# A change to a kernel

A Trainium2 kernel in Tile for eight cores. Each change is traced through the code before it is run; then its result is given, and at the end why.

## The inputs

From the reference program:

~~~python
kernel_name = 'mk_macaron_d1_jaxref_r8_e11100'
~~~

The reference program's inputs, by name, type and shape, before any split over the cores:

~~~text
L0_attn_x: bfloat16 [8, 256, 256]
L0_attn_Wq: bfloat16 [256, 2048]
L0_attn_bq: bfloat16 [2048]
L0_attn_Wk: bfloat16 [256, 2048]
L0_attn_bk: bfloat16 [2048]
L0_attn_Wv: bfloat16 [256, 2048]
L0_attn_bv: bfloat16 [2048]
L0_attn_Wo: bfloat16 [2048, 256]
L0_attn_bo: bfloat16 [256]
L0_ffn_router: bfloat16 [256, 8]
L0_ffn_w_up_gate: bfloat16 [8, 256, 352]
L0_ffn_w_down: bfloat16 [8, 176, 256]
L0_ffn_shared_w_up_gate: bfloat16 [256, 1408]
L0_ffn_shared_w_down: bfloat16 [704, 256]
~~~

## The kernel

This version passes the check below.

~~~python
import concourse.bass as bass
import concourse.tile as tile
from concourse import mybir
BF = mybir.dt.bfloat16
HF = mybir.dt.float16
F32 = mybir.dt.float32
ALU = mybir.AluOpType
AF = mybir.ActivationFunctionType
AX = mybir.AxisListType
NH = 16
SCALE = 1.0 / (128.0 ** 0.5)
CAP = 640.0
GROUP = [list(range(8))]
N_CORES = 8
def input_shard_spec():
    return {"L0_attn_x": (("core_a", "core_b", "hbm"), None, None)}
def kernel(tc: tile.TileContext, ins: dict, outs: list) -> None:
    nc = tc.nc
    V, S, G, T = nc.vector, nc.scalar, nc.gpsimd, nc.tensor
    out = outs[0]
    ET = mybir.EngineType
    def after(ins_, dep):
        tc.add_manual_dep(ins_.ins, dep.ins.name, mybir.DependencyInfo(mybir.DependencyClass.Sync, mybir.DependencyReason.DATA), reason="issue order")
    with (
        tc.tile_pool(name="const", bufs=1) as cp,
        tc.tile_pool(name="wts", bufs=1) as wp,
        tc.tile_pool(name="act", bufs=1) as ap_,
        tc.tile_pool(name="rot", bufs=3) as rp,
        tc.tile_pool(name="small", bufs=2) as sp,
        tc.tile_pool(name="pmm", bufs=5, space=bass.MemoryType.PSUM) as pmm,
        tc.tile_pool(name="pacc", bufs=1, space=bass.MemoryType.PSUM) as pacc,
        tc.tile_pool(name="ptr", bufs=2, space=bass.MemoryType.PSUM) as ptr,
        tc.manual_schedule(engines={ET.PE, ET.DVE, ET.Activation, ET.Pool, ET.SP}),
    ):
        xb = ap_.tile([128, 2, 256], BF, name="xb")
        nc.sync.dma_start(out=xb[:], in_=ins["L0_attn_x"][0].rearrange("(a p) d -> p a d", p=128))
        rt = wp.tile([128, 2, 8], BF, name="rt")
        nc.scalar.dma_start(out=rt[:], in_=ins["L0_ffn_router"].rearrange("(k p) e -> p k e", p=128))
        sgu = wp.tile([128, 2, 1408], BF, name="sgu")
        nc.sync.dma_start(out=sgu[:], in_=ins["L0_ffn_shared_w_up_gate"].rearrange("(k p) f -> p k f", p=128))
        mgu = [wp.tile([128, 8, 352], BF, name=f"mgu{k}") for k in range(2)]
        for k in range(2):
            nc.sync.dma_start(
                out=mgu[k][:], in_=ins["L0_ffn_w_up_gate"][:, k * 128 : (k + 1) * 128, :].rearrange("e p f -> p e f")
            )
        swdh = wp.tile([128, 256], BF, name="swdh")
        nc.scalar.dma_start(out=swdh[64:128, :], in_=ins["L0_ffn_shared_w_down"][640:704])
        S.preload_act_table(AF.Silu)
        swd = wp.tile([128, 5, 256], BF, name="swd")
        nc.sync.dma_start(out=swd[:], in_=ins["L0_ffn_shared_w_down"][0:640].rearrange("(k p) d -> p k d", p=128))
        mwd = wp.tile([128, 11, 256], BF, name="mwd")
        nc.sync.dma_start(out=mwd[:], in_=ins["L0_ffn_w_down"].rearrange("e i d -> (e i) d").rearrange("(p k) d -> p k d", k=11))
        mg = wp.tile([128, 2, 2, 1408], BF, name="mg")
        sh = wp.tile([128, 2, 2, 64], BF, name="sh")
        warm = cp.tile([128, 512], BF, name="warm")
        V.memset(warm[:], 0.0)
        onesm = cp.tile([128, 128], BF, name="onesm")
        G.memset(onesm[:], 1.0)
        ident = cp.tile([128, 128], HF, name="ident")
        G.affine_select(out=ident[:], in_=onesm[:], pattern=[[-1, 128]], compare_op=ALU.is_equal, fill=0.0, base=0, channel_multiplier=1)
        nhalf = cp.tile([128, 2], F32, name="nhalf")
        G.memset(nhalf[:], -0.5)
        upper = cp.tile([128, 128], BF, name="upper")
        G.affine_select(out=upper[:], in_=onesm[:], pattern=[[1, 128]], compare_op=ALU.is_gt, fill=0.0, base=0, channel_multiplier=-1)
        tri = cp.tile([128, 8], BF, name="tri")
        G.affine_select(out=tri[:], in_=onesm[:, 0:8], pattern=[[1, 8]], compare_op=ALU.is_gt, fill=0.0, base=0, channel_multiplier=-1)
        every_c = [cp.tile([128, 16], BF, name=f"every{i}") for i in range(2)]
        mine_c = [cp.tile([1, 16], BF, name=f"mine{i}") for i in range(2)]
        for i in range(2):
            G.memset(every_c[i][:], 0.0)
            G.memset(mine_c[i][:], 0.0)
        H = ap_.tile([128, 17, 256], HF, name="H")
        def late_consts():
            G.memset(swdh[0:64, :], 0.0)
            G.memset(H[0:64, 16, :], 0.0)
            G.tensor_copy(out=identb[:], in_=ident[:])
            G.affine_select(out=cmask[:], in_=warm[:, 0:128], pattern=[[-1, 128]], compare_op=ALU.is_ge, fill=-1.0e30, base=0, channel_multiplier=1)
        identb = cp.tile([128, 128], BF, name="identb")
        cmask = cp.tile([128, 128], BF, name="cmask")
        pid = V.partition_id()
        rmask = cp.tile([128, 128], BF, name="rmask")
        V.tensor_copy(out=rmask[:], in_=tri[:, bass.ds(pid, 1)].to_broadcast([128, 128]))
        def warm_up(n, dst=None):
            if dst is None:
                dst = pacc.tile([128, 512], F32, name="py")[:]
            for _ in range(n):
                T.matmul(dst, lhsT=warm[:, 0:128], rhs=warm[:], start=True, stop=True)
        warm_up(9)
        class Exchange:
            def __init__(self, outs, sems):
                self.outs = outs
                self.cm = tc.collective(replica_groups=GROUP, shared_outs=[o[:] for o in outs], sems=sems)
                self.cc = self.cm.__enter__()
            def send(self, i, dst, src, pat):
                inc = self.cc.remote_dma_broadcast_einops(dst, src, remote_sem=self.cc.sems[i], repeat=pat)
                return lambda: self.cc.wait_inc(self.cc.sems[i], inc, acquire=[self.outs[i][:]])
            def close(self):
                self.cm.__exit__(None, None, None)
        class LN:
            def __init__(self, x):
                self.x = x
                self.st = sp.tile([128, 2, 6], F32, name="st")
                self.mv = sp.tile([128, 2, 2], F32, name="mv")
                self.rs = sp.tile([128, 2], F32, name="rs")
                self.hi = ap_.tile([128, 2, 256], HF, name="hi")
                self.hT = ap_.tile([128, 2, 256], HF, name="hT")
            def stats(self, a):
                V.bn_stats(out=self.st[:, a, :], in_=self.x[:, a, :])
                V.bn_aggr(out=self.mv[:, a, :], in_=self.st[:, a, :])
            def rstd(self, a0, a1):
                V.tensor_scalar_add(self.rs[:, a0:a1], self.mv[:, a0:a1, 1], 1e-5)
                G.tensor_tensor(out=self.rs[:, a0:a1], in0=self.rs[:, a0:a1], in1=nhalf[:, a0:a1], op=ALU.pow)
            def norm(self, a, out, eng=V):
                eng.tensor_scalar(out=out, in0=self.x[:, a, :], scalar1=self.mv[:, a, 0:1], scalar2=self.rs[:, a : a + 1], op0=ALU.subtract, op1=ALU.mult)
            def hi_(self, a):
                self.norm(a, self.hi[:, a, :])
            def tr(self, a, eng, src=None, dst=None):
                src, dst = src or self.hi, dst or self.hT
                pt = ptr.tile([128, 2, 128], HF, name="pt")
                for k in range(2):
                    T.transpose(out=pt[:, k, :], in_=src[:, a, k * 128 : (k + 1) * 128], identity=ident[:])
                o = dst[:, :, a * 128 : (a + 1) * 128]
                if eng is V:
                    V.tensor_copy(out=o, in_=pt[:])
                else:
                    S.copy(out=o, in_=pt[:])
        def groups(n):
            sh_ = [("s", j) for j in range(5)] + [("h", 0)]
            mo_ = [("m", j) for j in range(11)]
            return [t[i : i + n] for t in (sh_, mo_) for i in range(0, len(t), n)]
        class FFN:
            def __init__(self, idx, ln):
                self.i, self.ln = idx, ln
                self.lo = ap_.tile([128, 2, 256], HF, name="lo")
                self.lT = ap_.tile([128, 2, 256], HF, name="lT")
                self.xf = ap_.tile([128, 2, 256], F32, name="xf")
                self.lg = sp.tile([128, 2, 8], F32, name="lg")
                self.top = sp.tile([128, 2, 8], F32, name="top")
                self.nav = sp.tile([128, 2], F32, name="nav")
                self.th = sp.tile([128, 2, 8], F32, name="th")
                self.sel = sp.tile([128, 2, 8], BF, name="sel")
                self.w = sp.tile([128, 2, 8], F32, name="w")
                self.wx = sp.tile([128, 2, 8, 16], HF, name="wx")
                self.rep = ap_.tile([128, 256], HF, name="rep")
                self.pp = {}
                self.py = {}
            def lo_(self, a, eng=V):
                self.ln.norm(a, self.xf[:, a, :], eng)
                eng.tensor_tensor(out=self.lo[:, a, :], in0=self.xf[:, a, :], in1=self.ln.hi[:, a, :], op=ALU.subtract)
            def lo_tr(self, a, eng):
                self.ln.tr(a, eng, self.lo, self.lT)
            def router(self, a):
                sl = slice(a * 128, (a + 1) * 128)
                pl = ptr.tile([128, 8], F32, name="pt")
                n = 0
                for src in (self.ln.hT, self.lT):
                    for k in range(2):
                        T.matmul(pl[:], lhsT=src[:, k, sl], rhs=rt[:, k, :], start=(n == 0), stop=(n == 3))
                        n += 1
                self.pl = pl
            def select(self, a):
                lg, top = self.lg[:, a, :], self.top[:, a, :]
                V.tensor_copy(out=lg, in_=self.pl[:])
                V.max(out=top, in_=lg)
                V.tensor_scalar(out=self.sel[:, a, :], in0=lg, scalar1=top[:, 1:2], scalar2=None, op0=ALU.is_ge)
            def nav_(self):
                V.tensor_tensor(out=self.nav[:], in0=self.top[:, :, 0], in1=self.top[:, :, 1], op=ALU.add)
                V.tensor_scalar_mul(self.nav[:], self.nav[:], -0.5)
            def counts(self):
                pc = ptr.tile([128, 8], F32, name="pt")
                for a in range(2):
                    T.matmul(pc[:], lhsT=onesm[:], rhs=self.sel[:, a, :], start=(a == 0), stop=(a == 1))
                return V.tensor_copy(out=mine_c[self.i][0:1, 0:8], in_=pc[0:1, :])
            def send(self, ex):
                i = self.i
                ex.send(0, every_c[i][0:8, :], mine_c[i][:], "R p f -> S (R p) f")()
                ex.close()
            def weights(self):
                for a in range(2):
                    S.activation(out=self.th[:, a, :], in_=self.lg[:, a, :], func=AF.Tanh, bias=self.nav[:, a : a + 1])
            def weights2(self):
                V.tensor_scalar(out=self.th[:], in0=self.th[:], scalar1=0.5, scalar2=0.5, op0=ALU.mult, op1=ALU.add)
                V.tensor_tensor(out=self.w[:], in0=self.th[:], in1=self.sel[:], op=ALU.mult)
            def replicate(self):
                pos = ptr.tile([128, 2, 8], F32, name="pt")
                ev = every_c[self.i][:, 0:8]
                T.matmul(pos[:, 0, :], lhsT=upper[:], rhs=self.sel[:, 0, :], start=True, stop=False)
                T.matmul(pos[:, 0, :], lhsT=rmask[:], rhs=ev, start=False, stop=True)
                T.matmul(pos[:, 1, :], lhsT=onesm[:], rhs=self.sel[:, 0, :], start=True, stop=False)
                T.matmul(pos[:, 1, :], lhsT=upper[:], rhs=self.sel[:, 1, :], start=False, stop=False)
                T.matmul(pos[:, 1, :], lhsT=rmask[:], rhs=ev, start=False, stop=True)
                for a in range(2):
                    V.scalar_tensor_tensor(
                        out=self.wx[:, a], in0=pos[:, a, :].unsqueeze(2).to_broadcast([128, 8, 16]), scalar=CAP,
                        in1=self.w[:, a, :].unsqueeze(2).to_broadcast([128, 8, 16]), op0=ALU.is_lt, op1=ALU.mult,
                    )
            def replicate2(self):
                prep = ptr.tile([128, 256], HF, name="pt")
                for a in range(2):
                    T.transpose(out=prep[:, a * 128 : (a + 1) * 128], in_=self.wx[:, a].rearrange("p e q -> p (e q)"), identity=ident[:])
                V.tensor_copy(out=self.rep[:], in_=prep[:])
            def lhs(self, kind, j, g, k):
                if kind == "s":
                    return sgu[:, k, g * 704 + j * 128 : g * 704 + (j + 1) * 128]
                if kind == "h":
                    return sh[:, k].rearrange("p g f -> p (g f)")
                return mg[:, k, g, :].rearrange("p (q k) -> p q k", k=11)[:, :, j]
            def up_mm(self, grp, sl, idle=0):
                n = sl.stop - sl.start
                pg = pmm.tile([128, len(grp), n], F32, name="ps")
                pu = pmm.tile([128, len(grp), n], F32, name="ps")
                warm_up(idle, pg[:].rearrange("p i t -> p (i t)"))
                for g, p in ((0, pg), (1, pu)):
                    for i, (kind, j) in enumerate(grp):
                        if kind == "h" and g == 1:
                            continue
                        for k in range(2):
                            T.matmul(p[:, i, :], lhsT=self.lhs(kind, j, g, k), rhs=self.ln.hT[:, k, sl], start=(k == 0), stop=(k == 1))
                self.pp[grp[0], sl.start] = (pg, pu)
            def up_act(self, grp, sl):
                n = sl.stop - sl.start
                pg, pu = self.pp.pop((grp[0], sl.start))
                sg = rp.tile([128, len(grp), n], F32, name="sg")
                kind, j = grp[0]
                m = len(grp) - (grp[-1][0] == "h")
                b = j + (11 if kind == "s" else 0)
                S.activation(out=sg[:, 0:m, :], in_=pg[:, 0:m, :], func=AF.Silu)
                if m < len(grp):
                    S.activation(out=sg[64:128, m, :], in_=pg[0:64, m, :], func=AF.Silu)
                V.tensor_tensor(out=H[:, b : b + m, sl], in0=pu[:, 0:m, :], in1=sg[:, 0:m, :], op=ALU.mult)
                if m < len(grp):
                    V.tensor_tensor(out=H[64:128, 16, sl], in0=pg[64:128, m, :], in1=sg[64:128, m, :], op=ALU.mult)
            def up(self, grp, sl):
                self.up_mm(grp, sl)
                self.up_act(grp, sl)
            def scale(self, grp, sl):
                i, n = grp[0][1], len(grp)
                V.tensor_tensor(
                    out=H[:, i : i + n, sl], in0=H[:, i : i + n, sl],
                    in1=self.rep[:, sl].unsqueeze(1).to_broadcast([128, n, sl.stop - sl.start]), op=ALU.mult,
                )
            def down(self, a, ks):
                if a not in self.py:
                    self.py[a] = (pacc if a == 0 else pmm).tile([128, 256], F32, name="py" if a == 0 else "ps")
                for i in ks:
                    rhs = mwd[:, i, :] if i < 11 else (swd[:, i - 11, :] if i < 16 else swdh[:])
                    T.matmul(self.py[a][:], lhsT=H[:, i, a * 128 : (a + 1) * 128], rhs=rhs, start=(i == 11), stop=(i == 10))
            def resid(self, a, xout):
                V.scalar_tensor_tensor(out=xout, in0=self.py[a][:], scalar=0.5, in1=self.ln.x[:, a, :], op0=ALU.mult, op1=ALU.add)
        SHK, MOK = list(range(11, 17)), list(range(11))
        G2, G4 = groups(2), groups(4)
        ALL, A0, A1 = slice(0, 256), slice(0, 128), slice(128, 256)
        ex1 = Exchange([every_c[0]], 1)
        ln1 = LN(xb)
        f1 = FFN(0, ln1)
        for a in range(2):
            ln1.stats(a)
            ln1.rstd(a, a + 1)
        late_consts()
        G.tensor_copy(out=sh[:], in_=sgu[:].rearrange("p k (g f) -> p k g f", g=2)[:, :, :, 640:704])
        for a in range(2):
            ln1.hi_(a)
        ln1.tr(0, V)
        ln1.tr(1, S)
        f1.lo_(0)
        f1.lo_(1)
        f1.up(G2[0], ALL)
        f1.lo_tr(0, V)
        f1.lo_tr(1, S)
        f1.router(0)
        f1.select(0)
        f1.router(1)
        f1.select(1)
        f1.nav_()
        f1.up_mm(G2[1], ALL)
        mg0 = mg[:, 0].rearrange("p g (e f) -> p g e f", e=8), mgu[0][:].rearrange("p e (g f) -> p g e f", g=2)
        S.copy(out=mg0[0][:, 0], in_=mg0[1][:, 0])
        G.tensor_copy(out=mg0[0][:, 1], in_=mg0[1][:, 1])
        m1 = f1.counts()
        f1.weights()
        f1.send(ex1)
        ex2 = Exchange([every_c[1]], 1)
        f1.up_mm(G2[2], ALL)
        warm_up(1)
        wq = wp.tile([128, 2, 2048], BF, name="wq")
        wk = wp.tile([128, 2, 2048], BF, name="wk")
        wv = wp.tile([128, 2, 2048], BF, name="wv")
        bias48 = wp.tile([48, 128], BF, name="bias48")
        wo = wp.tile([128, 16, 256], BF, name="wo")
        for i, n in enumerate(("L0_attn_bq", "L0_attn_bk", "L0_attn_bv")):
            d = nc.sync.dma_start(out=bias48[i * 16 : (i + 1) * 16, :], in_=ins[n].rearrange("(h d) -> h d", h=16))
            after(d, m1)
        bo1 = wp.tile([1, 256], BF, name="bo1")
        nc.sync.dma_start(out=bo1[:], in_=ins["L0_attn_bo"].rearrange("(o d) -> o d", o=1))
        nc.sync.dma_start(out=wo[:], in_=ins["L0_attn_Wo"].rearrange("(h p) d -> p h d", p=128))
        nc.sync.dma_start(out=wv[:], in_=ins["L0_attn_Wv"].rearrange("(k p) f -> p k f", p=128))
        nc.sync.dma_start(out=wq[:], in_=ins["L0_attn_Wq"].rearrange("(k p) f -> p k f", p=128))
        nc.sync.dma_start(out=wk[:], in_=ins["L0_attn_Wk"].rearrange("(k p) f -> p k f", p=128))
        def mg_copy(k):
            V.tensor_copy(out=mg[:, k].rearrange("p g (e f) -> p g e f", e=8), in_=mgu[k][:].rearrange("p e (g f) -> p g e f", g=2))
        mg_copy(1)
        f1.up_act(G2[1], ALL)
        f1.weights2()
        f1.up_mm(G2[3], ALL)
        f1.up_act(G2[2], ALL)
        f1.up_mm(G2[4], ALL)
        f1.up_act(G2[3], ALL)
        f1.replicate()
        f1.up_act(G2[4], ALL)
        f1.up_mm(G2[5], ALL)
        f1.replicate2()
        f1.scale(G2[3], ALL)
        f1.up_act(G2[5], ALL)
        f1.up_mm(G2[6], ALL)
        pb = ptr.tile([128, 48], BF, name="pt")
        T.transpose(out=pb[:], in_=bias48[:], identity=identb[0:48, 0:48])
        bT = cp.tile([128, 32], F32, name="bT")
        bvT = cp.tile([128, 16], F32, name="bvT")
        V.tensor_copy(out=bT[:], in_=pb[:, 0:32])
        V.tensor_copy(out=bvT[:], in_=pb[:, 32:48])
        V.tensor_scalar_mul(bT[:, 0:16], bT[:, 0:16], SCALE)
        prod = ap_.tile([128, 16, 256], F32, name="prod")
        boe = cp.tile([128, 256], HF, name="boe")
        def bvwo(h0, h1):
            G.tensor_tensor(out=prod[:, h0:h1, :], in0=wo[:, h0:h1, :], in1=bvT[:, h0:h1].unsqueeze(2).to_broadcast([128, h1 - h0, 256]), op=ALU.mult)
        def bvwo_sum(n):
            G.tensor_tensor(out=boe[:].unsqueeze(1) if n == 1 else prod[:, 0:n, :], in0=prod[:, 0:n, :], in1=prod[:, n : 2 * n, :], op=ALU.add)
        bvwo(0, 8)
        G.tensor_tensor(out=prod[0:1, 0, :], in0=prod[0:1, 0, :], in1=bo1[:], op=ALU.add)
        f1.scale(G2[4], ALL)
        f1.up_act(G2[6], ALL)
        f1.up_mm(G2[7], ALL)
        f1.scale(G2[5], ALL)
        f1.up_act(G2[7], ALL)
        f1.up_mm(G2[8], ALL)
        f1.scale(G2[6], ALL)
        f1.up_act(G2[8], ALL)
        f1.scale(G2[7], ALL)
        f1.scale(G2[8], ALL)
        S.preload_act_table(AF.Exp)
        f1.down(0, SHK)
        f1.down(0, MOK)
        x1 = ap_.tile([128, 2, 256], F32, name="x1")
        f1.resid(0, x1[:, 0, :])
        ln2 = LN(x1)
        ln2.stats(0)
        ln2.rstd(0, 1)
        bvwo(8, 12)
        f1.down(1, SHK)
        f1.down(1, MOK)
        ln2.hi_(0)
        f1.resid(1, x1[:, 1, :])
        ln2.tr(0, V)
        ln2.stats(1)
        ln2.rstd(1, 2)
        bvwo(12, 16)
        for n in (8, 4, 2, 1):
            bvwo_sum(n)
        ln2.hi_(1)
        hT = ln2.hT
        QT = ap_.tile([128, 256, 16], HF, name="QT")
        KT = ap_.tile([128, 16, 256], HF, name="KT")
        VV = ap_.tile([128, 2, 2048], HF, name="VV")
        OT = ap_.tile([128, 16, 256], HF, name="OT")
        def emit_v(a, c, eng, idle=0):
            ps = pmm.tile([128, 512], F32, name="ps")
            warm_up(idle, ps[:])
            for k in range(2):
                T.matmul(ps[:], lhsT=hT[:, k, a * 128 : (a + 1) * 128], rhs=wv[:, k, c * 512 : (c + 1) * 512], start=(k == 0), stop=(k == 1))
            o = VV[:, a, c * 512 : (c + 1) * 512]
            return (lambda: S.copy(out=o, in_=ps[:])) if eng is S else (lambda: V.tensor_copy(out=o, in_=ps[:]))
        def proj(w, j, idle=0):
            ps = pmm.tile([128, 2, 256], F32, name="ps")
            warm_up(idle, ps[:].rearrange("p i t -> p (i t)"))
            for i in range(2):
                for k in range(2):
                    T.matmul(ps[:, i, :], lhsT=w[:, k, (j + i) * 128 : (j + i + 1) * 128], rhs=hT[:, k, :], start=(k == 0), stop=(k == 1))
            return ps
        def emit_q(j, eng):
            ps = proj(wq, j)
            if eng is S:
                for i in range(2):
                    S.activation(out=QT[:, :, j + i], in_=ps[:, i, :], func=AF.Identity, bias=bT[:, j + i : j + i + 1], scale=SCALE)
            else:
                V.scalar_tensor_tensor(
                    out=QT[:, :, j : j + 2].rearrange("p t j -> p j t"), in0=ps[:], scalar=SCALE,
                    in1=bT[:, j : j + 2].unsqueeze(2).to_broadcast([128, 2, 256]), op0=ALU.mult, op1=ALU.add,
                )
        def emit_k(j, eng):
            ps = proj(wk, j)
            def on_act():
                for i in range(2):
                    S.activation(out=KT[:, j + i, :], in_=ps[:, i, :], func=AF.Identity, bias=bT[:, 16 + j + i : 17 + j + i])
            def on_dve():
                V.tensor_tensor(out=KT[:, j : j + 2, :], in0=ps[:], in1=bT[:, 16 + j : 18 + j].unsqueeze(2).to_broadcast([128, 2, 256]), op=ALU.add)
            return on_act if eng is S else on_dve
        class Unit:
            def __init__(self, a, h0):
                self.a, self.h0, self.po = a, h0, None
                self.n, self.sl = (4, 128) if a == 0 else (2, 256)
            def scores(self):
                a, n, sl = self.a, self.n, self.sl
                self.ps = ps = pmm.tile([128, n, sl], F32, name="ps")
                for i in range(n):
                    h = self.h0 + i
                    T.matmul(ps[:, i, :], lhsT=QT[:, 16 * h + 8 * a : 16 * h + 8 * a + 8, :], rhs=KT[:, h, 0:sl], start=True, stop=False)
                    T.matmul(ps[:, i, sl - 128 : sl], lhsT=ident[:], rhs=cmask[:], start=False, stop=True)
            def max_(self):
                self.nm = sp.tile([128, self.n], F32, name=f"nm{self.a}", bufs=4)
                V.tensor_reduce(out=self.nm[:], in_=self.ps[:], axis=AX.X, op=ALU.max, negate=True)
            def exp(self):
                self.P = rp.tile([128, self.n, self.sl], HF, name="P", bufs=6)
                self.ls = sp.tile([128, self.n], F32, name=f"ls{self.a}", bufs=4)
                for i in range(self.n):
                    S.activation(out=self.P[:, i, :], in_=self.ps[:, i, :], func=AF.Exp, bias=self.nm[:, i : i + 1], accum_out=self.ls[:, i : i + 1])
            def norm(self, eng):
                rl = sp.tile([128, self.n], F32, name=f"rl{self.a}", bufs=4)
                V.reciprocal(out=rl[:], in_=self.ls[:])
                if eng is G:
                    G.tensor_tensor(out=self.P[:], in0=self.P[:], in1=rl[:].unsqueeze(2).to_broadcast([128, self.n, self.sl]), op=ALU.mult)
                    return
                for i in range(self.n):
                    eng.tensor_scalar(out=self.P[:, i, :], in0=self.P[:, i, :], scalar1=rl[:, i : i + 1], scalar2=None, op0=ALU.mult)
            def trans(self):
                pt = ptr.tile([128, 4, 128], HF, name="pt")
                Pf = self.P[:].rearrange("p n s -> p (n s)")
                for i in range(4):
                    T.transpose(out=pt[:, i, :], in_=Pf[:, i * 128 : (i + 1) * 128], identity=ident[:])
                self.PT = rp.tile([128, 4, 128], HF, name="PT")
                V.tensor_copy(out=self.PT[:], in_=pt[:])
            def new_po(self, idle):
                self.po = pmm.tile([128, 4, 128], F32, name="ps")
                warm_up(idle, self.po[:].rearrange("p i t -> p (i t)"))
                return self.po
            def av(self):
                PT = self.PT
                self.po = po = self.po or self.new_po(0)
                for i in range(self.n):
                    h = self.h0 + i
                    ns = self.a + 1
                    for s in range(ns):
                        T.matmul(po[:, i, :], lhsT=VV[:, s, h * 128 : (h + 1) * 128], rhs=PT[:, i * ns + s, :], start=(s == 0), stop=(s == ns - 1))
        def o_evac(u, eng):
            o, i = OT[:, u.h0 : u.h0 + u.n, u.a * 128 : (u.a + 1) * 128], u.po[:, 0 : u.n, :]
            S.copy(out=o, in_=i) if eng is S else V.tensor_copy(out=o, in_=i)
        pys = [None]
        def emit_wo(a, h4):
            if pys[0] is None:
                pys[0] = pacc.tile([128, 2, 256], F32, name="py")
            py = pys[0][:, a, :]
            if h4 == 0:
                T.matmul(py, lhsT=onesm[:], rhs=boe[:], start=True, stop=False)
            for h in range(h4, h4 + 4):
                T.matmul(py, lhsT=OT[:, h, a * 128 : (a + 1) * 128], rhs=wo[:, h, :], start=False, stop=(h == 15))
        for c in range(4):
            emit_v(0, c, S)()
        ln2.tr(1, V)
        for j in range(0, 16, 2):
            emit_q(j, V if j % 4 == 0 else S)
        for j in range(0, 8, 2):
            emit_k(j, V if j % 4 == 0 else S)()
        emit_v(1, 0, V)()
        us = [Unit(a, h) for a, h in ((0, 0), (1, 0), (0, 4), (1, 2), (0, 8), (1, 4), (0, 12), (1, 6), (1, 8), (1, 10), (1, 12), (1, 14))]
        on_pool = (2, 4, 7)
        trans_at = (2, 3, 5, 5, 7, 7, 8, 10, 10, 11)
        K, VF = (lambda j, e: lambda: (e, emit_k(j, e))), (lambda c, e: lambda: (e, emit_v(1, c, e)))
        fills = {0: K(8, V), 1: VF(1, S), 2: K(10, V), 3: K(12, V), 4: VF(2, S), 5: K(14, V), 6: VF(3, S)}
        x2 = ap_.tile([128, 2, 256], F32, name="x2")
        ln3 = LN(x2)
        f2 = FFN(1, ln3)
        def x2_add(a):
            V.tensor_tensor(out=x2[:, a, :], in0=pys[0][:, a, :], in1=x1[:, a, :], op=ALU.add)
        wos = {5: [(0, 0)], 8: [(0, 4)], 10: [(0, 8)], 11: [(0, 12)]}
        NU = len(us)
        pend = []
        for i in range(NU):
            us[i].scores()
            us[i].max_()
            for u in pend:
                o_evac(u, S)
            if i in fills:
                e, ev = fills[i]()
            us[i].exp()
            if i in fills:
                ev()
            for w in wos.get(i, ()):
                emit_wo(*w)
            if i:
                us[i - 1].norm(G if i - 1 in on_pool else V)
            for u, t in zip(us, trans_at):
                if t == i:
                    u.trans()
            pend = [u for u, t in zip(us, trans_at) if t + 1 == i]
            for u in pend:
                u.av()
        for u in pend:
            o_evac(u, S)
        x2_add(0)
        us[11].norm(V)
        us[9].new_po(2)
        us[10].trans()
        ln3.stats(0)
        us[9].av()
        o_evac(us[9], S)
        emit_wo(1, 0)
        us[11].trans()
        ln3.rstd(0, 1)
        us[10].av()
        o_evac(us[10], S)
        emit_wo(1, 4)
        us[11].av()
        o_evac(us[11], S)
        S.preload_act_table(AF.Silu)
        emit_wo(1, 8)
        emit_wo(1, 12)
        ln3.hi_(0)
        ln3.tr(0, V)
        f2.lo_(0, G)
        x2_add(1)
        ln3.stats(1)
        ln3.rstd(1, 2)
        f2.up_mm(G4[0], A0)
        f2.up_mm(G4[1], A0)
        ln3.hi_(1)
        f2.up_act(G4[0], A0)
        f2.lo_tr(0, S)
        f2.up_mm(G4[2], A0)
        f2.router(0)
        f2.up_act(G4[1], A0)
        ln3.tr(1, V)
        f2.lo_(1)
        f2.select(0)
        f2.up_mm(G4[3], A0)
        f2.up_act(G4[2], A0)
        f2.lo_tr(1, S)
        f2.up_mm(G4[4], A0)
        f2.router(1)
        f2.select(1)
        f2.nav_()
        f2.up_act(G4[3], A0)
        f2.up_mm(G4[0], A1)
        f2.counts()
        f2.send(ex2)
        f2.up_act(G4[4], A0)
        f2.weights()
        f2.up_mm(G4[1], A1)
        f2.up_act(G4[0], A1)
        f2.weights2()
        f2.up_act(G4[1], A1)
        f2.up_mm(G4[2], A1)
        f2.replicate()
        f2.up_act(G4[2], A1)
        f2.up_mm(G4[3], A1)
        f2.replicate2()
        f2.scale(G4[2], A0)
        f2.up_act(G4[3], A1)
        f2.up_mm(G4[4], A1)
        f2.scale(G4[3], A0)
        f2.scale(G4[4], A0)
        f2.up_act(G4[4], A1)
        f2.down(0, SHK)
        f2.down(1, SHK)
        f2.down(0, MOK)
        xo = [ap_.tile([128, 256], BF, name=f"xo{a}") for a in range(2)]
        f2.scale(G4[2], A1)
        f2.scale(G4[3], A1)
        f2.resid(0, xo[0][:])
        f2.scale(G4[4], A1)
        f2.down(1, MOK)
        f2.resid(1, xo[1][:])
        every = [ap_.tile([128, 8, 256], BF, name=f"evx{a}") for a in range(2)]
        ov = out.rearrange("r (a p) d -> a p r d", p=128)
        ex3 = Exchange(every, 2)
        for a in range(2):
            ex3.send(a, every[a][:], xo[a][:], "R p f -> S p R f")()
        ex3.close()
        for a in range(2):
            (nc.sync if a == 0 else nc.scalar).dma_start(out=ov[a], in_=every[a][:])
~~~

## The check

Each version is built for the chip and then run in the instruction-level simulator with its race detector on. The run must end, and the outputs must be finite and agree with the reference within bounds. A version can fail by a data race, a semaphore race, a deadlock, NaN or inf, wrong values, a read of memory that it has not written, or a refusal by the build. The simulator fills memory that was never written with NaN and refuses most reads of bytes that still belong to an earlier tile. Tile gives a tile its slot at its first write; tiles of one tag take their slots in the order in which the code first writes them, while other ready work may be reordered; a deadlock over slots is found when the kernel is built.

## Change 1, to the kernel above

~~~diff
--- before.py
+++ after.py
@@ -461,8 +461,8 @@
             emit_k(j, V if j % 4 == 0 else S)()
         emit_v(1, 0, V)()
         us = [Unit(a, h) for a, h in ((0, 0), (1, 0), (0, 4), (1, 2), (0, 8), (1, 4), (0, 12), (1, 6), (1, 8), (1, 10), (1, 12), (1, 14))]
-        on_pool = (2, 4, 7)
-        trans_at = (2, 3, 5, 5, 7, 7, 8, 10, 10, 11)
+        on_pool = (0, 2, 4, 6, 8)
+        trans_at = (2, 3, 5, 5, 7, 7, 9, 9, 11, 11)
         K, VF = (lambda j, e: lambda: (e, emit_k(j, e))), (lambda c, e: lambda: (e, emit_v(1, c, e)))
         fills = {0: K(8, V), 1: VF(1, S), 2: K(10, V), 3: K(12, V), 4: VF(2, S), 5: K(14, V), 6: VF(3, S)}
         x2 = ap_.tile([128, 2, 256], F32, name="x2")
~~~

### Trace

1. The diff has one hunk with two lines.
   - `on_pool` goes from (2, 4, 7) to (0, 2, 4, 6, 8). This moves `norm` of units 0, 6 and 8 to Pool and of unit 7 to Vector. It touches tags `P`, `ls0/ls1` and `rl0/rl1`.
   - `trans_at` changes three entries: unit 6 from 8 to 9, unit 7 from 10 to 9, and unit 8 from 10 to 11. It touches tags `pt` (2 slots), `PT` (3 slots), `P` (6 slots), the `ps` banks (5 slots), and the `OT` columns written through `pend`.

2. Is the Pool form of `norm` legal for the new units? It runs `G.tensor_tensor(out=self.P[:], in0=self.P[:], in1=rl[:]...)`. `P` is from `rp` and `rl` from `sp`, both SBUF. The Trainium skill's GPSIMD page denies Pool PSUM, and no PSUM operand occurs. The shapes are [128,4,128] for units 0, 2, 4, 6 and [128,2,256] for unit 8. `rl` is written by `V.reciprocal` just before, and Tile draws that dependency. The operands are legal.

3. Does moving unit 0 to Pool close a cycle? Unit 0's `norm` comes in trip 1, after the `bvwo_sum` work on Pool, which depends only on `wo`, `bvT`, `bo1` and earlier sums. Its reader `us[0].trans()` is in trip 2. Nothing Pool waits for there depends on trip 2, so this costs time only.

4. Do the `P` slots still turn over? Unit i writes `P` in trip i, and with 6 slots it needs unit i-6 transposed.
   - Unit 6 needs unit 0 (trip 2), and unit 7 needs unit 1 (trip 3).
   - Units 8 and 9 need units 2 and 3 (trip 5).
   - Units 10 and 11 need units 4 and 5 (trip 7).
   Every release precedes its need. The four-slot `ls` and `nm` tags release at `norm` and `exp`, one trip after use or sooner.

5. Run `pend` by hand. It is rebuilt each trip by `[u for u, t in zip(us, trans_at) if t + 1 == i]`, and `av` runs on it in that trip.
   - Trip 3: unit 0. Trip 4: unit 1.
   - Trip 6: units 2, 3. Trip 8: units 4, 5.
   - Trip 9: t = 8 has no entry, so it is empty.
   - Trip 10: t = 9 gives units 6, 7, evacuated at the start of trip 11.
   - Trip 11: t = 10 has no entry, so it is empty.
   The loop ends at i = 11, so entries with t = 11, now units 8 and 9, never reach t + 1 = 12.

6. Are units 8 and 9 finished after the loop? `for u in pend: o_evac(u, S)` runs over an empty list. The tail then names `us[9].new_po(2)`, `us[9].av()`, `o_evac(us[9], S)`, followed by `us[10].av()`, `us[11].av()` and their evacuations. Unit 9 is covered. No line names `us[8]`. In the earlier version t = 10 put unit 8 into the trip-11 `pend`, which supplied both its `av` and its evacuation.

7. What is left unwritten? Unit 8 is `Unit(1, 8)` with n = 2. Its evacuation would write `OT[:, 8:10, 128:256]`. The other a = 1 units cover heads 0-7 (units 1, 3, 5, 7) and 10-15 (units 9, 10, 11). `OT` comes from `ap_` under its own name, and no memset touches it. These bytes therefore have no writer.

8. Are they read? The tail calls `emit_wo(1, 8)`, whose loop covers h = 8..11 with `lhsT=OT[:, h, a * 128 : (a + 1) * 128]`. At h = 8 and 9 that is exactly `OT[:, 8, 128:256]` and `OT[:, 9, 128:256]`. The matmul reads memory never written, which the simulator fills with NaN. If that were let through, `x2_add(1)` would carry it on.

9. Do the a = 0 heads still arrive in time?
   - `wos[8]` reads heads 4-7, evacuated in trip 7.
   - `wos[10]` reads heads 8-11, evacuated in trip 9.
   - `wos[11]` reads heads 12-15. Unit 6 is evacuated in trip 11 before `emit_wo` in that trip.
   All three hold.

10. Could slots block before that read? In trip 10 PE writes score 10 and the outputs of units 6 and 7, then score 11 in trip 11: four `ps` tiles after score 9, with five slots. The trip-11 evacuation precedes `exp` on Scalar and needs only completed `av` work. Unit 8's `pt` has its Vector copy as reader. Its `PT` has no reader, so its release waits only on that writer. No cycle appears.

11. The orphaned unit 8 is certain on every schedule, and nothing found earlier stops the run. The forecast is a read of never-written `OT` bytes in `emit_wo(1, 8)`. NaN in the output is the same fault met one step later.

Verdict before the run: it reads memory that it has not written, or goes out of bounds (chance of passing: 2 in 100).

### Result

The version read memory that it had not written, or went out of bounds.

~~~text
concourse.bass_interp.WorkerFailure: Worker process crashed during simulation: 1 (exit code 1), 2 (exit code 1), 3 (exit code 1), 4 (exit code 1), 5 (exit code 1), 6 (exit code 1), 7 (exit code 1), 8 (exit code 1)
Worker 1 raised RuntimeError: Attempt to read data for sbuf tensor OT_491 (id: 74) accessed memory that's uninitialized
(The other workers' errors are in this exception's `raised`, and on stderr.)
~~~

## Trying a fix

Steps 5 to 8 already found this fault. The message's `OT_491` (id: 74) is the `OT` tile, whose `OT[:, 8:10, 128:256]` lacks unit 8's writer when `emit_wo(1, 8)` reads it. The repair supplies unit 8's missing `av` and evacuation in the tail, keeping its later transpose and Pool `norm`.

~~~diff
--- before.py
+++ after.py
@@ -498,4 +498,6 @@
         x2_add(0)
         us[11].norm(V)
+        us[8].av()
+        o_evac(us[8], S)
         us[9].new_po(2)
         us[10].trans()
~~~

All eight a = 1 units now evacuate before their `emit_wo` reads. The tail writes four `ps` tiles, for units 8 to 11, over slots last held by scores 9 and 10 and by the outputs of units 6 and 7, all released by trip 11. `PT` holds units 8, 9 and 10, and unit 8's `av` frees the slot for unit 11. No wait cycle appears; the remaining risk is an unseen ordering fault. Chance of passing: 93 in 100.

The patched version passed the check.

The run confirms that the two tail lines close the fault under the simulator's check; the patched version was not run on a chip. The patch cures it and keeps both changed lines. Unit 8's `av` stays outside the loop, where the kernel before the change had it in trip 11. Setting only unit 8's entry in `trans_at` back to 10 is another place to mend; no run tested that.

## Why change 1 failed

The rule comes from the code: `pend` takes units with `t + 1 == i`, and `i` stops at 11, so an entry of 11 gets its `trans()` in the loop and needs explicit `av()` and `o_evac` lines in the tail. Before the change only unit 9 stood at 11, and the tail named it.

A chip would be harmed too: the output projection would use stale bytes in place of the attention of heads 8 and 9 for the second 128 rows.

The trace in hindsight. Steps 5 to 8 decided it: the hand run of `pend`, the list of units named in the tail, the range without a writer and its reader. They hold on a recount. The first result settles that no refusal by the build stopped the kernel and that the simulator objected to `OT` before any NaN was reported. Step 10's slot count of four new `ps` tiles against five slots also holds. The patched version, which keeps the new `on_pool` and `trans_at`, passed, which bears out steps 2 to 4 and 9: the Pool form of `norm`, the turnover of `P` and the a = 0 heads were no obstacle.

To carry over. When a table that schedules pipeline stages by trip is edited, list for every unit which loop trip or tail line runs each later stage, and check that an entry at the last trip has its remaining stages written out after the loop.
